# A change to a kernel

A Trainium2 kernel in raw Bass. Each change is traced through the code before it is run; then its result is given, and at the end why.

## The inputs

From the reference program:

~~~python
kernel_name = 'mk_decoder_postln_d1_seqx_r8_197fe4'
~~~

The reference program's inputs, by name, type and shape:

~~~text
x: float32 [16, 56, 256]
ctx_1024: float32 [16, 1500, 128]
L0_attn_Wq: float32 [16, 256, 16]
L0_attn_bq: float32 [16, 16]
L0_attn_Wk: float32 [16, 256, 16]
L0_attn_bk: float32 [16, 16]
L0_attn_Wv: float32 [16, 256, 16]
L0_attn_bv: float32 [16, 16]
L0_attn_Wo: float32 [256, 256]
L0_attn_bo: float32 [256]
L0_xattn_Wq: float32 [256, 2048]
L0_xattn_Wk: float32 [128, 2048]
L0_xattn_Wv: float32 [128, 2048]
L0_xattn_Wo: float32 [2048, 256]
L0_xattn_gq: float32 [128]
L0_xattn_gk: float32 [128]
L0_ffn_proj1: float32 [1024, 256]
L0_ffn_proj1_bias: float32 [1024]
L0_ffn_proj2: float32 [256, 1024]
L0_ffn_proj2_bias: float32 [256]
L0_ffn_gate_w: float32 [256, 8]
~~~

## The kernel

This version passes the check below. Parts that the changes do not touch are left out, as marked.

~~~python
import concourse.bass as bass
from concourse import mybir
from contextlib import ExitStack
F32 = mybir.dt.float32
F32R = mybir.dt.float32r
ALU = mybir.AluOpType
ACT = mybir.ActivationFunctionType
AX = mybir.AxisListType
B, T, E = 16, 56, 256
C, SK = 128, 1500
NH, HD = 16, 16
XH, XD = 16, 128
FF = 1024
P = 128
TOK = B * T
NT = TOK // P
EC = E // P
KT = 12
KP = SK // KT
UH = 8
UW = UH * T
# ... lines 22 to 25 left out
def overlay(nc, name, shape, dt=F32):
    with nc.sbuf_tensor(name, shape, dt) as t:
        return t
def rsqrt_refine(dve, link, y, a, t, gain=1.0):
# ... lines 30 to 33 left out
def linker(dve, sem):
    n = [0]
    def link(ins):
        n[0] += 1
        ins.then_inc(sem, 1)
        dve.wait_ge(sem, n[0])
    return link
def self_attention(nc, a, ident, gains, x_nat, xT, x1T_hi, x1T_lo, qo, wk_parts, xq_lo, vo_stored):
    ctx = ExitStack()
    with ctx:
        def sb(name, shape, dt=F32):
            return ctx.enter_context(nc.sbuf_tensor(name, shape, dt))
        def sem(name):
            return ctx.enter_context(nc.semaphore(name))
        PAIRS = B // 2
        NP = 4
        wq = sb("sa_wq", [P, EC, E])
        wk = sb("sa_wk", [P, EC, E])
        wv = sb("sa_wv", [P, EC, E])
        wo = wk
        bias = sb("sa_bias", [P, 3, EC])
        bo = sb("sa_bo", [P, E])
# ... lines 56 to 59 left out
        vbd = sb("sa_vbd", [P, B, NH // 2, 2 * HD])
        probs = sb("sa_probs", [P, NP, NH, 64])
# ... lines 62 to 64 left out
        stat = sb("sa_stat", [P, NT, 6])
        mv = sb("sa_mv", [P, NT, 2])
        rmax = sb("sa_rmax", [P, NP, NH])
        rsum = sb("sa_rsum", [P, 2, NH])
        lna = sb("sa_lna", [P, NT])
        lnl = sb("sa_lnl", [P, NT])
        lny = sb("sa_lny", [P, NT])
        lnt = sb("sa_lnt", [P, NT])
        ps = ctx.enter_context(nc.psum_tensor("sa_ps", [P, 8, 512], F32))
        scratch = qo[:, :, :].rearrange("p h t -> p (h t)")
        xwvT = scratch[:, 0:XH * C].rearrange("p (h c) -> p h c", h=XH)
        xwo = scratch[:, XH * C:XH * (C + E)].rearrange("p (h e) -> p h e", h=XH)
        vo = scratch[:, XH * (C + E):XH * (C + 2 * E)]
        xwq = scratch[:, XH * (C + 2 * E):XH * (C + 2 * E) + EC * XH * XD]
        xq_hi = wk_parts[:, :, :].rearrange("p s n -> p (s n)")
        WQ_PART = EC * XH * XD // PAIRS
        q_loaded, v_loaded, bias_loaded, ident_loaded, x_loaded, o_loaded, xvo_loaded, xwq_loaded = (
# ... lines 82 to 88 stand in the diff
        qT_mm, kT_mm, v_mm, qT_ready, kT_ready, v_low, v_high = (
            sem("sa_qT_mm"), sem("sa_kT_mm"), sem("sa_v_mm"), sem("sa_qT_ready"), sem("sa_kT_ready"),
            sem("sa_v_low"), sem("sa_v_high"))
        s_mm, s_masked, max_ready, shifted, exped, sum_ready, normed = (
            sem("sa_s_mm"), sem("sa_s_masked"), sem("sa_max_ready"), sem("sa_shifted"), sem("sa_exped"),
            sem("sa_sum_ready"), sem("sa_normed"))
        pT_mm, pT_ready, y_mm, yT_ready = sem("sa_pT_mm"), sem("sa_pT_ready"), sem("sa_y_mm"), sem("sa_yT_ready")
# ... lines 96 to 101 left out
        GROUPS = (0, 4), (4, NT)
        block = ctx.enter_context(nc.Block())
        @block.sync
        def _(sp):
# ... lines 106 to 118 left out
            sp.wait_ge(vo_ready, XH // 4)
            half = XH * E // 2
            sp.dma_start(a.vo.rearrange("p h e -> p (h e)")[:, 0:half], vo[:, 0:half]).then_inc(vo_stored, 16)
            sp.wait_ge(vo_ready, XH // 2)
            sp.dma_start(a.vo.rearrange("p h e -> p (h e)")[:, half:], vo[:, half:]).then_inc(vo_stored, 16)
        @block.gpsimd
        def _(pool):
            pool.memset(qT[:, :, TOK:TOK + 8], 0.0).then_inc(cleared, 1)
            pool.memset(vbd[:, :, :, :], 0.0).then_inc(cleared, 1)
            pool.memset(probs[:, :, :, :], 0.0).then_inc(cleared, 1)
# ... lines 129 to 141 left out
            for p in range(PAIRS):
# ... lines 143 to 148 left out
                if p >= 5:
                    for n in ((0, 1, 2), (3, 4), (5, 6))[p - 5]:
                        pool.tensor_tensor(x_nat[:, n, :], x_nat[:, n, :], bo[:, :], ALU.add).then_inc(xb_ready, 1)
        @block.scalar
        def _(act):
# ... lines 154 to 176 left out
            def take_pT(p):
                act.wait_ge(pT_mm, p + 1)
                if p >= 2:
                    act.wait_ge(y_mm, p - 1)
                act.activation(pT[:, p % 2, :, :], ps[:, 0:2, :].rearrange("p k (g q) -> p (k g) q", q=P),
                               ACT.Copy).then_inc(pT_ready, 1)
            def take_y(p):
                act.wait_ge(y_mm, p + 1)
                for i in range(EC):
                    act.activation(yT[:, i, 2 * p * T:2 * (p + 1) * T], ps[:, 2 + p % 2, i * 128:i * 128 + 2 * T],
                                   ACT.Identity, bias=bias[:, 2, i:i + 1]).then_inc(yT_ready, 1)
            def take_vo(m):
                act.wait_ge(vo_mm, m + 1)
                act.activation(vo[:, m * 2 * E:(m + 1) * 2 * E], ps[:, 6 + m % 2, :], ACT.Copy).then_inc(vo_ready, 1)
            def table(g):
                tiles = slice(*GROUPS[g])
# ... lines 193 to 196 left out
            def x1T_high(n):
                act.wait_ge(x1T_mm, n + 1)
                act.activation(x1T_hi[:, :, n * P:(n + 1) * P],
                               ps[:, n % 4, 0:EC * P].rearrange("p (k t) -> p k t", k=EC),
# ... lines 201 to 206 left out
            for p in range(PAIRS):
# ... lines 208 to 212 left out
                part = slice(p * WQ_PART, (p + 1) * WQ_PART)
                act.activation(xq_hi[:, part], xwq[:, part], ACT.Copy).then_inc(xq_hi_ready, 1)
                for m in VO_BESIDE.get(p, ()):
# ... lines 216 to 228 stand in the diff
        @block.vector
        def _(dve):
            link = linker(dve, dve_chain)
            dve.memset(pT[:, 0, 0:4, :], 0.0).then_inc(warm_set, 1)
            dve.wait_ge(bias_loaded, 48)
            for m in range(4):
                i, n = divmod(m, 2)
                dve.wait_ge(kT_mm, m + 1)
                for par in range(2):
                    dve.tensor_scalar(kT2[:, i, par, n * UW:(n + 1) * UW], ps[:, 4 + m, 0:UW],
                                      bias[:, 1, i:i + 1], parity[:, par:par + 1],
                                      ALU.add, ALU.mult).then_inc(kT_ready, 1)
            def take_v(m):
                dve.wait_ge(v_mm, m + 1)
                dve.tensor_copy(vbd[64:64 + T, 4 * m:4 * m + 4, :, HD:2 * HD],
                                ps[64:64 + T, m, :].rearrange("p (b g d) -> p b g d", b=4, d=HD)
                                ).then_inc(v_high, 1)
            def head_rows(p):
# ... lines 247 to 251 left out
                for i in range(EC):
                    for o in range(2):
                        col = 2 * T * i + T * o
                        dve.scalar_tensor_tensor(
                            probs[:, p % NP, 8 * i + o:8 * i + 8:2, 0:T], ps[:, 4:8, col:col + T], HD ** -0.5,
                            causal[:, :].unsqueeze(1).broadcast_to([P, 4, T]), ALU.mult, ALU.add
                        ).then_inc(s_masked, 1)
                dve.wait_ge(s_masked, 4 * (p + 1))
                dve.tensor_reduce(rmax[:, p % NP, :], probs[:, p % NP, :, 0:T], AX.X, ALU.max).then_inc(max_ready, 1)
# ... lines 261 to 266 left out
            def stats(n):
                dve.wait_ge(o_mm, n + 1)
                dve.wait_ge(xb_ready, n + 1)
                link(dve.tensor_tensor(z[:, n, :], ps[:, 4 + n % 2, 0:E], z[:, n, :], ALU.add))
                link(dve.bn_stats(stat[:, n, :], z[:, n, :]))
                dve.bn_aggr(mv[:, n, :], stat[:, n, :]).then_inc(stat_ready, 1)
            def variances(g):
                tiles = slice(*GROUPS[g])
                dve.wait_ge(stat_ready, tiles.stop)
                dve.tensor_scalar(lna[:, tiles], mv[:, tiles, 1], LN_EPS, None, ALU.add).then_inc(ln_table, 1)
# ... lines 277 to 322 left out
        def _(pe):
# ... lines 324 to 327 left out
            for w, base, done in ((wq, 0, qT_mm), (wk, 4, kT_mm)):
                if w is wk:
                    pe.wait_ge(k_loaded, 16)
                for m in range(4):
# ... lines 332 to 335 left out
                    mm.then_inc(done, 1)
# ... lines 337 to 377 left out
            def weigh(p):
# ... lines 379 to 387 left out
                mm.then_inc(y_mm, 1)
# ... lines 389 to 399 left out
            def project_vo(m):
                if m == 0:
                    pe.wait_ge(xvo_loaded, 32)
                    pe.wait_ge(s_masked, 4 * PAIRS)
                if m >= 2:
                    pe.wait_ge(vo_ready, m - 1)
                for h in (2 * m, 2 * m + 1):
                    mm = pe.matmul(ps[:, 6 + m % 2, (h % 2) * E:(h % 2 + 1) * E], xwvT[:, h, :], xwo[:, h, :],
                                   start=True, stop=True)
                mm.then_inc(vo_mm, 1)
            def turn_x1(n):
                pe.wait_ge(x1_ready, n + 1)
                if n == 0:
                    pe.wait_ge(yT_ready, 2 * PAIRS)
                if n >= 4:
                    pe.wait_ge(lo_ready, n - 3)
                for k in range(EC):
                    mm = pe.transpose(ps[:, n % 4, k * P:(k + 1) * P], z[:, n, k * P:(k + 1) * P], ident[:, :])
                mm.then_inc(x1T_mm, 1)
# ... lines 419 to 422 left out
            for p in range(PAIRS):
# ... lines 424 to 429 left out
                    project_out(n)
                for m in VO_BESIDE.get(p, ()):
                    project_vo(m)
# ... lines 433 to 444 stand in the diff
def query_path(nc, a, ident, gains, x1T_hi, x1T_lo, qo, wk_parts, xq_lo, wk_in, ctxT_in, wk_loaded, ctxT_loaded,
               x_nat, vo_stored):
    ctx = ExitStack()
    with ctx:
        def sb(name, shape, dt=F32):
            return ctx.enter_context(nc.sbuf_tensor(name, shape, dt))
        def sem(name):
            return ctx.enter_context(nc.semaphore(name))
        QH = 4
        wq_hi = wk_parts
        wq_lo = xq_lo[:, :].rearrange("p (k n) -> p k n", k=EC)
        wkT = sb("xq_wkT", [P, XH, C])
# ... lines 457 to 464 left out
        ps = ctx.enter_context(nc.psum_tensor("xq_ps", [P, 8, 512], F32))
        wkT_loaded = [sem(f"xq_wkT_loaded{i}") for i in range(XH // QH)]
        x1_stored, gains_ready = sem("xq_x1_stored"), sem("xq_gains_ready")
        q_mm, squared, mean_ready, table_ready, qn_ready, dve_chain, act_chain = (
# ... lines 469 to 473 left out
        V = (XH // QH) * NT
        TURN_LAG, QP_LAG = 2, 3
        @block.sync
        def _(sp):
            for i in range(XH // QH):
                heads = slice(i * QH, (i + 1) * QH)
                sp.dma_start(wkT[:, heads, :], a.xk_wT.rearrange("(h d) c -> d h c", d=XD)[:, heads, :]
                             ).then_inc(wkT_loaded[i], 16)
            sp.dma_start(a.x1.rearrange("(n p) e -> p n e", p=P), x_nat[:, :, :]).then_inc(x1_stored, 16)
            sp.dma_start(wk_in, a.xk_w).then_inc(wk_loaded, 16)
            for b in range(2):
                sp.dma_start(ctxT_in[:, b, :, :].rearrange("c t p -> c (t p)"), a.ctxT[b]
                             ).then_inc(ctxT_loaded[b], 16)
# ... lines 487 to 525 left out
        def _(act):
            act.wait_ge(gains_ready, 1)
            for v in range(V + TURN_LAG):
                if v < V:
# ... lines 530 to 532 left out
                    act.activation(sq[:, v % 2, :], ps[:, v % 4, :], ACT.Square).then_inc(squared, 1)
# ... lines 534 to 546 left out
        def _(dve):
            link = linker(dve, dve_chain)
            dve.tensor_tensor(gqk[:, :], gains[:, 0:1], gains[:, 1:2], ALU.mult).then_inc(gains_ready, 1)
            for v in range(V + QP_LAG):
                i = v % 2
                if v < V:
                    dve.wait_ge(squared, v + 1)
# ... lines 554 to 556 left out
                if v >= QP_LAG:
# ... lines 558 to 562 left out
                    dve.tensor_copy(qo[:, QH * quarter:QH * (quarter + 1), n * P:(n + 1) * P],
                                    ps[:, 6 + w % 2, :].rearrange("p (g t) -> p g t", g=QH)).then_inc(qp_ready, 1)
# ... lines 565 to 572 left out
class Phase:
# ... lines 574 to 583 left out
    def within(self, first, last):
        return self.b is None or first <= self.b <= last
# ... lines 586 to 588 left out
def each_phase(eng, body, loop_end):
# ... lines 590 to 594 left out
    for b in range(loop_end, B + 1):
# ... lines 596 to 598 left out
        eng.wait_ge(s, value)
STEPS = 2 * KT
SHIFT_LAG = KT + 2
DEN_LAG = SHIFT_LAG + 1
# ... lines 603 to 608 stand in the diff
    if ph.b is not None:
        u = 2 * ph.b + h
        return KT * u + t + (u - 2 + (t > TD) if u >= 2 else 0)
    return ph.at(2 * (KT + 1), (KT + 1) * h + t - 2 + (t > TD))
def pos_d(ph, h):
    if ph.b is not None:
        u = 2 * ph.b + h
        return min(KT * u + TD + 1, STEPS * B) + u - 2
    return ph.at(2 * (KT + 1), (KT + 1) * h + TD - 1)
def bank_s(ph, j):
    h, t = divmod(j, KT)
# ... lines 620 to 622 left out
def closes(ph, j):
    return j % KT == TD and (ph.b is None or 2 <= 2 * ph.b + j // KT <= 2 * B + 1)
def lagged(ph, j, lag):
    y = j - lag
    return y if ph.b is None or 0 <= STEPS * ph.b + y < STEPS * B else None
def vector_shifts(ph, y):
# ... lines 629 to 634 stand in the diff
    if j % 4 or not ph.within(-1, 14):
        return None
# ... lines 637 to 643 stand in the diff
            return ctx.enter_context(nc.sbuf_tensor(name, shape, dt))
        def sem(name):
            return ctx.enter_context(nc.semaphore(name))
        wk_hi, wk_lo = wk_parts[:, 0, :], wk_parts[:, 1, :]
# ... lines 648 to 650 left out
        q_hi = sb("xa_q_hi", [P, 2, UH, T], F32R)
        q_lo = sb("xa_q_lo", [P, 2, UH, T], F32R)
        scores = sb("xa_scores", [P, STEPS, UH, T])
# ... lines 654 to 660 left out
        ss = sb("xa_ss", [KP, KT, XH])
        lg = sb("xa_lg", [KP, KT, XH])
        nt = sb("xa_nt", [KP, KT, XH])
        rk = sb("xa_rk", [KP, 2, KT, XH])
        ones = sb("xa_ones", [KP, P])
        spare = sb("xa_spare", [KP, 1])
        k_ps = ctx.enter_context(nc.psum_tensor("xa_k_ps", [P, 2, 2, 512], F32))
        s_ps = ctx.enter_context(nc.psum_tensor("xa_s_ps", [P, 2, 512], F32))
        o_ps = ctx.enter_context(nc.psum_tensor("xa_o_ps", [P, 2, 512], F32))
        def score_slot(j):
            return scores[0:KP, j % STEPS, :, :].rearrange("p h q -> p (h q)")
        def squares(ph, j):
            if ph.b == -1:
                return scores[0:KP, KT + 4 * (j % 2):KT + 4 * (j % 2) + 3, :, :].rearrange("p s h q -> p (s h q)")[:, 0:UH * XD]
# ... lines 675 to 680 left out
        k_done, squared, summed = sem("xa_k_done"), sem("xa_squared"), sem("xa_summed")
# ... lines 682 to 692 left out
        def add_den(eng, ph, y):
            hy = (y // KT) % 2
            wait(eng, exp_done, ph.at(STEPS, y + 1))
# ... lines 696 to 701 left out
            else:
                wait(eng, den_done, ph.at(STEPS, y))
# ... lines 704 to 706 left out
        def _(sp):
            def load_ctxT(ph):
                src = a.ctxT[ph.b] if ph.b is not None else a.ctxT[bass.ds(ph.at(1, 0), 1)].rearrange("o c k -> (o c) k")
                sp.dma_start(ctxT_in[:, ph.parity(), :, :].rearrange("c t p -> c (t p)"), src
                             ).then_inc(ctxT_loaded[ph.parity()], 16)
# ... lines 712 to 716 left out
            def body(ph):
                if ph.within(-1, 14):
                    wait(sp, pv_done, ph.at(STEPS, 0))
# ... lines 720 to 724 left out
                if ph.b == B - 1:
                    sp.wait_ge(k_done, STEPS * B)
                    sp.dma_start(vo[:, :, :], a.vo).then_inc(vo_loaded, 16)
            each_phase(sp, body, 12)
        @block.gpsimd
        def _(pool):
            pool.memset(ones[:, :], 1.0).then_inc(ones_set, 1)
            pool.wait_ge(ones_set, 1)
            def q_low(ph, h):
                pool.wait_ge(qhi_ready, ph.at(2, h + 1))
                pool.tensor_tensor(q_lo[:, h, :, :], qo[:, UH * h:UH * h + UH, ph.tokens()],
                                   q_hi[:, h, :, :].bitcast(F32), ALU.subtract).then_inc(qlo_ready, 1)
            def body(ph):
# ... lines 738 to 740 left out
                for j in range(STEPS):
                    h, t = divmod(j, KT)
                    y = lagged(ph, j, SHIFT_LAG)
                    if y is not None and not vector_shifts(ph, y):
                        if y % KT == 0:
                            pool.wait_ge(gmax_ready, ph.at(2, y // KT + 1))
                        if ph.b == B - 1:
                            pool.wait_ge(shift_done, ph.at(STEPS, y))
                        wait(pool, exp_done, ph.at(STEPS, y - 1))
# ... lines 750 to 754 left out
                    if ph.within(0, 15) and t == KT - 1:
                        wait(pool, max_done, ph.at(2 * (KT - 1), (KT - 1) * (h + 1)))
                        wait(pool, shift_done, ph.at(STEPS, KT * (h - 1)))
# ... lines 758 to 764 left out
        def _(act):
            def q_high(ph, h):
                act.activation(q_hi[:, h, :, :], qo[:, UH * h:UH * h + UH, ph.tokens()], ACT.Copy
                               ).then_inc(qhi_ready, 1)
            def split_high(ph, c):
                i = ph.parity()
                act.wait_ge(ctxT_loaded[i], 16 * (ph.b // 2 + 1) if ph.b is not None else
# ... lines 772 to 776 left out
            def body(ph):
                for j in range(STEPS):
                    h, t = divmod(j, KT)
                    if ph.within(-1, 14):
                        wait(act, k_done, ph.at(STEPS, STEPS + j + 1))
                        wait(act, summed, ph.at(STEPS, STEPS + j - 1))
                        k_cols = k_ps[0:KP, j % 2, :, :].rearrange("p k n -> p (k n)")
                        for g in range(vector_heads(ph), UH):
                            head = UH * (j % 2) + g
# ... lines 786 to 788 left out
                        act.activation(squares(ph, j), k_cols[:, 0:vector_heads(ph) * XD], ACT.Square
                                       ).then_inc(squared, 1)
# ... lines 791 to 801 left out
                    if y is not None:
                        wait(act, shift_done, ph.at(STEPS, y + 1))
                        wait(act, pv_done, ph.at(STEPS, y - NPR + 1))
                        wait(act, den_done, ph.at(STEPS, y - NPR + 1))
                        act.activation(probs[0:KP, y % NPR, :], shifted[:, y % 2, :], ACT.Exp).then_inc(exp_done, 1)
# ... lines 807 to 814 left out
                    if t == 4 and ph.within(0, 15) and not (ph.b == 15 and h == 1):
                        if h == 1:
                            act.wait_ge(s_done, pos_s(ph, KT - 1) + 1)
                        elif ph.b != 0:
                            act.wait_ge(s_done, pos_s(ph.shift(-1), STEPS - 1) + 1)
                        q_high(ph.shift(h), 1 - h)
            act.wait_ge(wk_loaded, 16)
            split_high(Phase(0), 0)
            for c in range(4):
                part = slice(c * 512, (c + 1) * 512)
                act.activation(wk_hi[:, part], wk_in[:, part], ACT.Copy).then_inc(wk_hi_ready, 1)
# ... lines 826 to 828 left out
        def _(dve):
# ... lines 830 to 834 left out
            def body(ph):
                for j in range(STEPS):
                    h, t = divmod(j, KT)
                    if ph.within(0, 15):
# ... lines 839 to 841 left out
                        wait(dve, shift_done, ph.at(STEPS, j - STEPS + 1))
                        dve.tensor_tensor(scores[0:KP, j, :, :],
                                          s_ps[0:KP, bank_s(ph, j), 0:UW].rearrange("p (g q) -> p g q", q=T),
                                          rk[:, ph.parity(), t, UH * h:UH * h + UH].unsqueeze(2)
                                          .broadcast_to([KP, UH, T]), ALU.mult).then_inc(s_taken, 1)
                    if (ph.within(-1, 14) and j >= 1) or (ph.within(0, 15) and j == 0):
                        i = (j - 1) % STEPS
                        of = ph if j >= 1 else ph.shift(-1)
                        dve.wait_ge(squared, ph.at(STEPS, STEPS + j))
# ... lines 851 to 863 left out
                    for step, ahead, g in ((13, 1, slice(0, 6)), (1, 0, slice(6, 12))):
# ... lines 865 to 867 left out
                        if j == step:
                            dve.wait_ge(summed, ph.at(STEPS, STEPS + KT if ahead else STEPS))
                            dve.tensor_scalar(ss[:, g, :], ss[:, g, :], 1.0 / XD, RMS_EPS, ALU.mult, ALU.add
                                              ).then_inc(mean_ready, 1)
                        if j == step + 1:
                            dve.wait_ge(table_ready, ph.at(2, n))
                            count = [0]
                            def link(ins):
                                count[0] += 1
                                ins.then_inc(newton, 1)
                                dve.wait_ge(newton, ph.at(6, 3 * (n - 1) + count[0]))
# ... lines 879 to 881 left out
                    if y is not None and vector_shifts(ph, y):
                        if y % KT == 0:
                            dve.wait_ge(gmax_ready, ph.at(2, y // KT + 1))
                        dve.wait_ge(shift_done, ph.at(STEPS, y))
                        dve.wait_ge(exp_done, ph.at(STEPS, y - 1))
# ... lines 887 to 891 left out
                    if closes(ph, j):
# ... lines 893 to 899 left out
                        dve.wait_ge(pv_done, ph.at(STEPS, KT * (h - 1)))
# ... lines 901 to 907 left out
            dve.wait_ge(wk_loaded, 16)
# ... lines 909 to 916 left out
        def _(pe):
# ... lines 918 to 927 left out
            def body(ph):
                for j in range(STEPS):
                    h, t = divmod(j, KT)
                    if ph.within(-1, 14):
# ... lines 932 to 934 left out
                        wait(pe, squared, ph.at(STEPS, STEPS + j - 1))
# ... lines 936 to 945 left out
                    if closes(ph, j):
                        pe.wait_ge(den_done, ph.at(STEPS, KT * (h - 1)))
# ... lines 948 to 953 left out
                    if y is not None:
                        ty, hy, of = y % KT, (y // KT) % 2, ph.shift(y // STEPS)
                        if ty == 0:
                            wait(pe, o_taken, ph.at(2, y // KT - 1))
                            if hy == 0:
                                pe.wait_ge(nat_loaded[of.parity()], 16 * (of.b // 2 + 1) if of.b is not None else
                                           of.pair * 16 + 16 * (of.i // 2 + 1))
# ... lines 961 to 969 stand in the diff
            return ctx.enter_context(nc.sbuf_tensor(name, shape, dt))
        def sem(name):
            return ctx.enter_context(nc.semaphore(name))
        FC = FF // P
        NHB = 4
        vo_hi = sb("om_vo_hi", [P, XH, E], F32R)
        q_hi = sb("om_q_hi", [P, 4, UH, P], F32R)
        q_lo = sb("om_q_lo", [P, 4, UH, P], F32R)
        w1_hi = sb("om_w1_hi", [P, EC, FF], F32R)
        w1 = overlay(nc, "om_w1", [P, EC, FF])
        w1_lo = sb("om_w1_lo", [P, EC, FF], F32R)
        w2_hi = sb("om_w2_hi", [P, FC, E], F32R)
        w2 = overlay(nc, "om_w2", [P, FC, E])
        w2_lo = sb("om_w2_lo", [P, FC, E], F32R)
        b1 = sb("om_b1", [P, FC])
        b2 = sb("om_b2", [P, E])
        ident = sb("om_ident", [P, P])
        x1 = sb("om_x1", [P, NT, E])
        z = sb("om_z", [P, NT, E])
        x2T_hi = sb("om_x2T_hi", [P, EC, TOK], F32R)
        x2T_lo = sb("om_x2T_lo", [P, EC, TOK], F32R)
        xb = sb("om_xb", [P, NT, E])
        h_in = sb("om_h", [P, NHB, UW])
        stat = sb("om_stat", [P, NT, 6])
        mv = sb("om_mv", [P, NT, 2])
        lna = sb("om_lna", [P, 2, NT])
        lnl = sb("om_lnl", [P, 2, NT])
        lny = sb("om_lny", [P, 2, NT])
        lnt = sb("om_lnt", [P, 2, NT])
        ps = ctx.enter_context(nc.psum_tensor("om_ps", [P, 8, 512], F32))
        x1_loaded, w_loaded, b_loaded = sem("om_x1_loaded"), sem("om_w_loaded"), sem("om_b_loaded")
# ... lines 1001 to 1004 left out
        z_mm, stat_ready, ln_a, ln_l, ln_y, x2_ready, xb_ready = (
            sem("om_z_mm"), sem("om_stat_ready"), sem("om_ln_a"),
            sem("om_ln_l"), sem("om_ln_y"), sem("om_x2_ready"), sem("om_xb_ready"))
        x2T_mm, x2T_hi_ready, x2T_lo_ready, h_mm, h_ready, h_hi_ready, h_lo_ready, y_mm, out_ready, stored, dve_chain = (
# ... lines 1009 to 1011 left out
        GROUPS = ((0, 4), (4, 7)), ((0, 4), (4, 6), (6, 7))
        TURN_BEFORE = 3
        HALF_TILES = (4, NT)
# ... lines 1015 to 1018 left out
        def _(sp):
            sp.dma_start(x1[:, :, :], a.x1.rearrange("(n p) e -> p n e", p=P)).then_inc(x1_loaded, 16)
            sp.dma_start(ident[:, :], a.ident).then_inc(x1_loaded, 16)
            sp.dma_start(w1[:, :, :], a.w1T.rearrange("(k p) f -> p k f", p=P)).then_inc(w_loaded, 16)
            sp.dma_start(w2[:, :, :], a.w2T.rearrange("(k p) e -> p k e", p=P)).then_inc(w_loaded, 16)
            sp.dma_start(b1[:, :], a.b1).then_inc(b_loaded, 16)
            sp.dma_start(b2[:, :], a.b2.partition_broadcast(P)).then_inc(b_loaded, 16)
            for n in range(NT):
                sp.wait_ge(out_ready, n + 1)
# ... lines 1028 to 1034 stand in the diff
                m, g = (2 * n + h // UH) % 4, slice(h % UH, h % UH + heads)
# ... lines 1036 to 1042 stand in the diff
                              vo_hi[:, 2 * c:2 * c + 2, :].bitcast(F32), ALU.subtract).then_inc(vo_lo_ready[c % 2], 1)
        @block.gpsimd
        def _(pool):
            for c in range(1, XH // 2, 2):
                vo_low(pool, c)
            for i, (w, hi, lo) in enumerate(((w1, w1_hi, w1_lo), (w2, w2_hi, w2_lo))):
                pool.wait_ge(w_hi_ready, i + 1)
                pool.tensor_tensor(lo[:, :, :], w[:, :, :], hi[:, :, :].bitcast(F32), ALU.subtract).then_inc(w_lo_ready, 1)
            pool.wait_ge(b_loaded, 32)
            for n in range(NT):
                pool.wait_ge(x2_ready, n + 1)
                pool.tensor_tensor(xb[:, n, :], z[:, n, :], b2[:, :], ALU.add).then_inc(xb_ready, 1)
        @block.scalar
# ... lines 1056 to 1065 stand in the diff
            def table(i, g, count):
                tiles = slice(*GROUPS[i][g])
                act.wait_ge(ln_a, count)
                act.activation(lnl[:, i, tiles], lna[:, i, tiles], ACT.Ln).then_inc(ln_l, 1)
                act.wait_ge(ln_l, count)
                act.activation(lny[:, i, tiles], lnl[:, i, tiles], ACT.Exp, scale=-0.5).then_inc(ln_y, 1)
            def x2T_high(n):
                act.wait_ge(x2T_mm, n + 1)
# ... lines 1074 to 1087 stand in the diff
                x2T_high(n)
            table(0, 1, 2)
            act.wait_ge(b_loaded, 32)
            for m in range(2 * FC):
                n, f = divmod(m, FC)
                if m == TURN_BEFORE:
                    for tile in range(4, NT):
# ... lines 1095 to 1098 left out
                act.activation(h_in[:, m % NHB, :], ps[:, 2 + m % 4, 0:UW], ACT.Gelu,
# ... lines 1100 to 1103 left out
                if m == 0:
                    act.wait_ge(q_lo_ready, q_piece_count(NT - 1, XH - 1))
                act.activation(hT_hi[:, f, n * UW:(n + 1) * UW], h_in[:, m % NHB, :], ACT.Copy
# ... lines 1107 to 1111 left out
        def _(dve):
            link = linker(dve, dve_chain)
            def q_low(n):
# ... lines 1115 to 1125 stand in the diff
                tiles = slice(*GROUPS[i][g])
                dve.wait_ge(stat_ready, NT * i + tiles.stop)
                dve.tensor_scalar(lna[:, i, tiles], mv[:, tiles, 1], LN_EPS, None, ALU.add).then_inc(ln_a, 1)
            def normalise(i, g, count):
                tiles = slice(*GROUPS[i][g])
                dve.wait_ge(ln_a, count)
                dve.wait_ge(ln_y, count)
                link(rsqrt_refine(dve, link, lny[:, i, tiles], lna[:, i, tiles], lnt[:, i, tiles]))
                for n in range(*GROUPS[i][g]):
                    dve.tensor_scalar(z[:, n, :], z[:, n, :], mv[:, n, 0:1], lny[:, i, n:n + 1],
                                      ALU.subtract, ALU.mult).then_inc(out_ready if i else x2_ready, 1)
            def x2T_low(n):
                dve.wait_ge(x2T_hi_ready, n + 1)
# ... lines 1139 to 1152 stand in the diff
                    normalise(0, 0, 1)
                if n == 5:
                    for tile in range(0, 4):
                        x2T_low(tile)
            variances(0, 1, 2)
            normalise(0, 1, 2)
            for m in range(2 * FC):
                n, f = divmod(m, FC)
                if m == TURN_BEFORE:
                    for tile in range(4, NT):
                        x2T_low(tile)
                if m % 2:
                    dve.wait_ge(h_ready, m + 1)
                    link(dve.tensor_copy(hT_hi[:, f, n * UW:(n + 1) * UW], h_in[:, m % NHB, :]))
                else:
                    dve.wait_ge(h_hi_ready, m // 2 + 1)
                dve.tensor_tensor(hT_lo[:, f, n * UW:(n + 1) * UW], h_in[:, m % NHB, :],
# ... lines 1170 to 1176 stand in the diff
                        normalise(1, g, 3 + g)
        @block.tensor
        def _(pe):
            def three(out, l_hi, l_lo, r_hi, r_lo, first, last):
                pe.matmul(out, l_hi, r_hi, start=first, stop=False)
# ... lines 1182 to 1194 stand in the diff
                               vo_hi[:, h, :], vo_lo[:, h, :], h == 0, h == XH - 1)
                mm.then_inc(z_mm, 1)
            def turn(n):
                pe.wait_ge(x2_ready, n + 1)
                if n == 4:
                    pe.wait_ge(x2T_lo_ready, 2)
                for k in range(EC):
                    mm = pe.transpose(ps[:, turn_bank(n), k * P:(k + 1) * P], z[:, n, k * P:(k + 1) * P], ident[:, :])
                mm.then_inc(x2T_mm, 1)
            def up(n):
# ... lines 1205 to 1208 left out
                for f in range(FC):
                    m = n * FC + f
                    if m == TURN_BEFORE:
                        for tile in range(4, NT):
# ... lines 1213 to 1215 left out
                    for k in range(EC):
                        cols = slice(n * UW, (n + 1) * UW)
                        mm = three(ps[:, 2 + m % 4, 0:UW], w1_hi[:, k, f * P:(f + 1) * P],
# ... lines 1219 to 1225 stand in the diff
                turn(n)
            project_out(NT - 1)
            up(0)
            up(1)
            for n in range(NT):
                pe.wait_ge(h_lo_ready, FC if n < 3 else 2 * FC)
                if n >= 4:
                    pe.wait_ge(stat_ready, NT + n - 3)
                rows = slice(n * P, (n + 1) * P)
                for f in range(FC):
                    mm = three(ps[:, (6, 7, 0, 1)[n % 4], 0:E], hT_hi[:, f, rows], hT_lo[:, f, rows],
                               w2_hi[:, f, :], w2_lo[:, f, :], f == 0, f == FC - 1)
                mm.then_inc(y_mm, 1)
# ... lines 1239 to 1244 stand in the diff
            qo = ctx.enter_context(nc.sbuf_tensor("qo", [P, XH, TOK], F32))
            vo = overlay(nc, "vo", [P, XH, E])
            wk_parts = ctx.enter_context(nc.sbuf_tensor("wk_parts", [P, 2, XH * XD], F32R))
            ctxT_in = ctx.enter_context(nc.sbuf_tensor("ctxT_in", [P, 2, KT, KP], F32))
            probs = ctx.enter_context(nc.sbuf_tensor("probs", [P, NPR, UW], F32))
            wk_in = probs[:, :, :].rearrange("p n q -> p (n q)")[:, 0:XH * XD]
            wk_loaded = ctx.enter_context(nc.semaphore("wk_loaded"))
            ctxT_loaded = [ctx.enter_context(nc.semaphore(f"ctxT_loaded{i}")) for i in range(2)]
            vo_stored = ctx.enter_context(nc.semaphore("vo_stored"))
            xT = overlay(nc, "xT", [P, EC, TOK])
            with nc.sbuf_tensor("x1T_lo", [P, EC, TOK], F32R) as x1T_lo, \
                    nc.sbuf_tensor("x1T_hi", [P, EC, TOK], F32R) as x1T_hi, \
                    nc.sbuf_tensor("xq_lo", [P, EC * XH * XD], F32R) as xq_lo, \
                    nc.sbuf_tensor("x_nat", [P, NT, E], F32) as x_nat, \
                    nc.sbuf_tensor("ident", [P, P], F32) as ident, nc.sbuf_tensor("gains", [P, 2], F32) as gains:
# ... lines 1260 to 1270 stand in the diff
    from concourse.bass_utils import run_bass_kernel_spmd
    g = {k: np.asarray(v) for k, v in inputs.items()}
    def heads_in(w):
        return w.transpose(1, 0, 2).reshape(E, NH * HD)
# ... lines 1275 to 1278 left out
    x = g["x"].reshape(TOK, E)
    ctx = g["ctx_1024"]
    host = {
# ... lines 1282 to 1284 left out
        "ctxT": ctx.reshape(B, KP, KT, C).transpose(0, 3, 2, 1).reshape(B, C, SK),
# ... lines 1286 to 1305 left out
    a.x1 = nc.dram_tensor("x1_scratch", (TOK, E), F32, kind="Internal").ap()
    a.vo = nc.dram_tensor("vo_scratch", (P, XH, E), F32, kind="Internal").ap()
# ... lines 1308 to 1310 left out
~~~

## The check

Each version is built for the chip and then run in the instruction-level simulator with its race detector on. The run must end, and the outputs must be finite and agree with the reference within bounds. A version can fail by a data race, a semaphore race, a deadlock, NaN or inf, wrong values, a read of memory that it has not written, or a refusal by the build. The simulator fills memory that was never written with NaN and refuses most reads of bytes that still belong to an earlier tile.

## Change 1, to the kernel above

~~~diff
--- before.py
+++ after.py
@@ -82,7 +82,7 @@
             sem("sa_q_loaded"), sem("sa_v_loaded"), sem("sa_bias_loaded"), sem("sa_ident_loaded"),
             sem("sa_x_loaded"), sem("sa_o_loaded"), sem("sa_xvo_loaded"), sem("sa_xwq_loaded"))
         WARM = 3
-        VO_BESIDE = {5: (0, 1), 6: (2, 3), 7: (4,)}
+        VO_BESIDE = {5: (0, 1), 6: (2, 3)}
         OUT_BESIDE = {6: (0, 1), 7: (2, 3)}
         warm_set, k_loaded = sem("sa_warm_set"), sem("sa_k_loaded")
         cleared, xb_ready = sem("sa_cleared"), sem("sa_xb_ready")
@@ -216,13 +216,14 @@
                     take_vo(m)
             table(0)
             take_y(PAIRS - 1)
+            take_vo(4)
             take_vo(5)
             x1T_high(0)
             x1T_high(1)
-            take_vo(6)
             table(1)
             x1T_high(2)
             x1T_high(3)
+            take_vo(6)
             take_vo(7)
             for n in range(*GROUPS[1]):
                 x1T_high(n)
@@ -433,12 +434,11 @@
             weigh(PAIRS - 1)
             for n in range(4, NT):
                 project_out(n)
+            project_vo(4)
             project_vo(5)
-            turn_x1(0)
-            turn_x1(1)
+            for n in range(*GROUPS[0]):
+                turn_x1(n)
             project_vo(6)
-            turn_x1(2)
-            turn_x1(3)
             project_vo(7)
             for n in range(*GROUPS[1]):
                 turn_x1(n)
@@ -603,6 +603,7 @@
 PV_LAG = SHIFT_LAG + 3
 TD = 5
 NPR = 6
+EARLY = 2
 WH = 6
 def pos_s(ph, j):
     h, t = divmod(j, KT)
@@ -629,6 +630,16 @@
     return ph.b is not None and (ph.b == B - 1 and y % 4 != 3 or ph.b == B)
 def vector_adds(ph, y):
     return ph.b is not None and ph.b == B and y % 2 == 1
+def early_products(ph, j):
+    if ph.b == B - 1 and j >= 4:
+        first, last = j - 4, j - 3
+    elif ph.b == B and j % 2 == 0 and j <= 16:
+        first, last = STEPS - 4 + j // 2, STEPS - 3 + j // 2
+    elif ph.b == B and j == 17:
+        first, last = STEPS + 5, EARLY * XH
+    else:
+        return []
+    return [divmod(i, XH) for i in range(first, last)]
 def vector_heads(ph):
     return UH if ph.b == -1 else WH
 def split_at(ph, j):
@@ -637,7 +648,8 @@
     if j == 20:
         return (2, 0) if ph.within(-1, 13) else None
     return (1, j // 4 + 1)
-def cross_attention(nc, a, qo, wk_parts, ctxT_in, probs, wk_in, wk_loaded, ctxT_loaded, vo, vo_loaded):
+def cross_attention(nc, a, qo, wk_parts, ctxT_in, probs, wk_in, wk_loaded, ctxT_loaded, vo, vo_loaded,
+                    early_ps):
     ctx = ExitStack()
     with ctx:
         def sb(name, shape, dt=F32):
@@ -961,9 +973,15 @@
                         wait(pe, exp_done, ph.at(STEPS, y + 1))
                         pe.matmul(o_ps[:, hy, 0:UW], ctx_nat[:, of.parity(), ty, :], probs[0:KP, y % NPR, :],
                                   start=(ty == 0), stop=(ty == KT - 1)).then_inc(pv_done, 1)
+                    for n, head in early_products(ph, j):
+                        if n == 0 and head == 0:
+                            pe.wait_ge(vo_loaded, 16)
+                            pe.wait_ge(squared, STEPS * B)
+                        pe.matmul(early_ps[:, n, 0:E], qo[:, head, n * P:(n + 1) * P], vo[:, head, :],
+                                  start=(head == 0), stop=(head == XH - 1))
             pe.wait_ge(ones_set, 1)
             each_phase(pe, body, 14)
-def output_and_mlp(nc, a, qo, hT_hi, hT_lo, vo, vo_lo, vo_loaded):
+def output_and_mlp(nc, a, qo, hT_hi, hT_lo, vo, vo_lo, early_ps):
     ctx = ExitStack()
     with ctx:
         def sb(name, shape, dt=F32):
@@ -1028,7 +1046,7 @@
                 sp.dma_start(a.out[n * P:(n + 1) * P, :], z[:, n, :]).then_inc(stored, 16)
             sp.wait_ge(stored, 16 * NT)
         def q_pieces(n):
-            heads = UH if n else UH // 2
+            heads = UH if n > EARLY else UH // 2
             out = []
             for piece in range(XH // heads):
                 h = piece * heads
@@ -1036,7 +1054,7 @@
                 out.append((q_hi[:, m, g, :], q_lo[:, m, g, :], qo[:, h:h + heads, n * P:(n + 1) * P], piece))
             return out
         def q_piece_count(n, h):
-            return 2 * n + 3 + h // UH if n else h // (UH // 2) + 1
+            return 2 * (n - EARLY) + 3 + h // UH if n > EARLY else h // (UH // 2) + 1
         def vo_low(eng, c):
             eng.wait_ge(vo_hi_ready, c + 1)
             eng.tensor_tensor(vo_lo[:, 2 * c:2 * c + 2, :], vo[:, 2 * c:2 * c + 2, :],
@@ -1056,10 +1074,10 @@
         def _(act):
             def q_high(n):
                 for hi, _, src, piece in q_pieces(n):
-                    if n >= 2:
-                        act.wait_ge(z_mm, n - 1)
+                    if n >= EARLY + 2:
+                        act.wait_ge(z_mm, n - EARLY - 1)
                     act.activation(hi, src, ACT.Copy).then_inc(q_hi_ready, 1)
-                    if n == 0:
+                    if n == EARLY:
                         for c in (2 * piece, 2 * piece + 1):
                             act.activation(vo_hi[:, 2 * c:2 * c + 2, :], vo[:, 2 * c:2 * c + 2, :],
                                            ACT.Copy).then_inc(vo_hi_ready, 1)
@@ -1074,14 +1092,11 @@
                 act.activation(x2T_hi[:, :, n * P:(n + 1) * P],
                                ps[:, turn_bank(n), 0:EC * P].rearrange("p (k t) -> p k t", k=EC),
                                ACT.Copy).then_inc(x2T_hi_ready, 1)
-            act.wait_ge(vo_loaded, 16)
-            q_high(0)
-            q_high(1)
-            for n in range(2, NT):
+            for n in range(EARLY, NT):
                 q_high(n)
-                if n in (3, 4):
+                if n in (EARLY + 2, EARLY + 3):
                     act.wait_ge(w_loaded, 32)
-                    w, hi = ((w1, w1_hi), (w2, w2_hi))[n - 3]
+                    w, hi = ((w1, w1_hi), (w2, w2_hi))[n - EARLY - 2]
                     act.activation(hi[:, :, :], w[:, :, :], ACT.Copy).then_inc(w_hi_ready, 1)
             table(0, 0, 1)
             for n in range(0, 4):
@@ -1115,11 +1130,10 @@
                 for hi, lo, src, piece in q_pieces(n):
                     dve.wait_ge(q_hi_ready, q_piece_count(n, 0) + piece)
                     dve.tensor_tensor(lo, src, hi.bitcast(F32), ALU.subtract).then_inc(q_lo_ready, 1)
-                    if n == 0:
+                    if n == EARLY:
                         vo_low(dve, 2 * piece)
-            def stats(i, n, bank, done, other):
-                dve.wait_ge(done, n + 1)
-                link(dve.tensor_tensor(z[:, n, :], ps[:, bank, 0:E], other[:, n, :], ALU.add))
+            def stats(i, n, sums, other):
+                link(dve.tensor_tensor(z[:, n, :], sums, other[:, n, :], ALU.add))
                 link(dve.bn_stats(stat[:, n, :], z[:, n, :]))
                 dve.bn_aggr(mv[:, n, :], stat[:, n, :]).then_inc(stat_ready, 1)
             def variances(i, g, count):
@@ -1139,14 +1153,16 @@
                 dve.tensor_tensor(x2T_lo[:, :, n * P:(n + 1) * P],
                                   ps[:, turn_bank(n), 0:EC * P].rearrange("p (k t) -> p k t", k=EC),
                                   x2T_hi[:, :, n * P:(n + 1) * P].bitcast(F32), ALU.subtract).then_inc(x2T_lo_ready, 1)
-            q_low(0)
-            q_low(1)
-            for n in range(NT):
+            q_low(EARLY)
+            q_low(EARLY + 1)
+            dve.wait_ge(x1_loaded, 32)
+            for n in range(EARLY):
+                stats(0, n, early_ps[:, n, 0:E], x1)
+            for n in range(EARLY, NT):
                 if n + 2 < NT:
                     q_low(n + 2)
-                if n == 0:
-                    dve.wait_ge(x1_loaded, 32)
-                stats(0, n, 4 + n % 4, z_mm, x1)
+                dve.wait_ge(z_mm, n - EARLY + 1)
+                stats(0, n, ps[:, 4 + n % 4, 0:E], x1)
                 if n == 3:
                     variances(0, 0, 1)
                 if n == 4:
@@ -1170,7 +1186,8 @@
                                   hT_hi[:, f, n * UW:(n + 1) * UW].bitcast(F32), ALU.subtract).then_inc(h_lo_ready, 1)
             for n in range(NT):
                 dve.wait_ge(xb_ready, n + 1)
-                stats(1, n, (6, 7, 0, 1)[n % 4], y_mm, xb)
+                dve.wait_ge(y_mm, n + 1)
+                stats(1, n, ps[:, (6, 7, 0, 1)[n % 4], 0:E], xb)
                 for g in range(3):
                     if n == GROUPS[1][g][1] - 1:
                         variances(1, g, 3 + g)
@@ -1182,13 +1199,13 @@
                 pe.matmul(out, l_hi, r_lo, start=False, stop=False)
                 return pe.matmul(out, l_lo, r_hi, start=False, stop=last)
             def project_out(n):
-                if n >= 4:
+                if n >= EARLY + 4:
                     pe.wait_ge(stat_ready, n - 3)
                 for h in range(XH):
                     if h % (UH // 2) == 0:
                         pe.wait_ge(q_hi_ready, q_piece_count(n, h))
                         pe.wait_ge(q_lo_ready, q_piece_count(n, h))
-                    if n == 0:
+                    if n == EARLY:
                         pe.wait_ge(vo_lo_ready[(h // 2) % 2], h // 4 + 1)
                     m = (2 * n + h // UH) % 4
                     mm = three(ps[:, 4 + n % 4, 0:E], q_hi[:, m, h % UH, :], q_lo[:, m, h % UH, :],
@@ -1219,7 +1236,7 @@
                                    w1_lo[:, k, f * P:(f + 1) * P], x2T_hi[:, k, cols], x2T_lo[:, k, cols],
                                    k == 0, k == EC - 1)
                     mm.then_inc(h_mm, 1)
-            for n in range(NT - 1):
+            for n in range(EARLY, NT - 1):
                 project_out(n)
             pe.wait_ge(x1_loaded, 32)
             for n in range(4):
@@ -1239,6 +1256,8 @@
 class Arrays:
     pass
 def program(nc, a):
+    with nc.psum_tensor("early_ps", [P, EARLY, 512], F32) as early_ps:
+        pass
     with ExitStack() as outer:
         vo_loaded = outer.enter_context(nc.semaphore("vo_loaded"))
         with ExitStack() as ctx:
@@ -1260,11 +1279,12 @@
                 self_attention(nc, a, ident, gains, x_nat, xT, x1T_hi, x1T_lo, qo, wk_parts, xq_lo, vo_stored)
                 query_path(nc, a, ident, gains, x1T_hi, x1T_lo, qo, wk_parts, xq_lo, wk_in, ctxT_in, wk_loaded,
                            ctxT_loaded, x_nat, vo_stored)
-            cross_attention(nc, a, qo, wk_parts, ctxT_in, probs, wk_in, wk_loaded, ctxT_loaded, vo, vo_loaded)
+            cross_attention(nc, a, qo, wk_parts, ctxT_in, probs, wk_in, wk_loaded, ctxT_loaded, vo, vo_loaded,
+                            early_ps)
         hT_hi = outer.enter_context(nc.sbuf_tensor("hT_hi", [P, FF // P, TOK], F32R))
         hT_lo = outer.enter_context(nc.sbuf_tensor("hT_lo", [P, FF // P, TOK], F32R))
         vo_lo = outer.enter_context(nc.sbuf_tensor("vo_lo", [P, XH, E], F32R))
-        output_and_mlp(nc, a, qo, hT_hi, hT_lo, vo, vo_lo, vo_loaded)
+        output_and_mlp(nc, a, qo, hT_hi, hT_lo, vo, vo_lo, early_ps)
 def kernel(**inputs):
     import numpy as np
     import concourse.bacc as bacc
~~~

### Trace

1. The diff in order.
 - `VO_BESIDE` loses entry 7. ACT and PE tails of `self_attention` move vo 4 and vo 6 (bank 6, `vo_mm`, `vo_ready`).
 - `EARLY = 2` and `early_products` are new.
 - Cross-attention PE gains fp32 matmuls into `early_ps[:, n, 0:E]`, with waits on `vo_loaded` and `squared`.
 - `q_pieces`, `q_piece_count`, `q_high`, `q_low` and `project_out` start at tile 2, so `z_mm` counts shift by 2.
 - ACT loses its `vo_loaded` wait.
 - `stats` takes its operand directly, and its wait moves to callers.
 - `early_ps`, `[P, 2, 512]`, is allocated and released before everything else.

2. Does the vo reordering deadlock? PE now runs `weigh(7)`, out 4 to 6, vo 4, vo 5, turns 0 to 3, vo 6, vo 7. ACT runs `table(0)`, `take_y(7)`, vo 4, vo 5, high 0, high 1, `table(1)`, high 2, high 3, vo 6, vo 7.
 - PE vo 4 waits `vo_ready` 3, met by takes 0 to 3 beside p=5 and 6. Vo 5 waits 4, also met.
 - Turns 0 to 3 wait for `x1_ready` and `yT_ready` 16, both reachable after `table(0)` and `take_y(7)`.
 - Vo 6 waits 5 and vo 7 waits 6; ACT performs takes 4 and 5 before any later PE product is needed.
 - `table(1)` still stands between high 1 and high 2, so DVE's requirement there is unchanged. DVE's tail order is not printed, but no new edge is placed before `table(1)`.

3. Are banks 6 and 7 safe there? Vo 4 reuses bank 6 after `vo_ready` 3, meaning take 2 ended. Vo 6 reuses it after 5, meaning take 4 ended. Vo 5 and vo 7 follow likewise on bank 7. Turns use banks 0 to 3 and out products use 4 and 5. SP's thresholds 4 and 8 still name the first four and all eight pieces. No overlap appears.

4. Are the 32 early products complete? In phase 15, j=4 gives index 0, (0,0); j=23 gives 19, (1,3). In phase 16, even j from 0 to 16 gives 20 to 28; j=17 gives 29, 30, 31. Every index appears once, ascending. Head 0 starts and head 15 stops each tile. PE unrolls from 14 and `each_phase` reaches B, so both phases have a concrete `b`; loop phases have None and return an empty list. The loop sits beside `if y is not None`, so j=17 is not gated by the lagged y.

5. Which banks does `early_ps` hold, and who used them? It is allocated first and released, so it names banks 0 and 1, those of `k_ps[:, 0]`. Their reader is ACT's Square over `k_cols`. Key steps run through phase 14, 24 each for 16 batches: `STEPS * B` = 384. DVE's phase 15, j=0 wait is `at(24, 24)` = 360 + 24 = 384, the same final count. PE waits that value at (0,0), so all key reads have ended. `s_ps` is banks 4 and 5, `o_ps` 6 and 7. The Trainium skill's PSUM page says a starting matmul clears only the bank it writes; interleaved score and value groups in other banks keep their partial sums.

6. Are the matmul inputs written? `vo` lies right after `qo`, over `wk_parts`: 16*256*4 = 16384 bytes against 2*2048*4 = 16384. SP loads it after `k_done` 384, when the key weights are dead. PE waits `vo_loaded` 16, a full DMA count. `qo` columns 0 to 255 belong to batches 0 to 4. At phase 15 PE has waited `o_taken` for batches far later, while current writes use columns from about 784 up. The writing line is not printed, but the distance is ten batches. Operands are fp32 in SBUF, 128 by 128 and 128 by 256, output within one bank; legal.

7. Can the two new PE waits hang? `squared` 384 comes from ACT at phase 14, j=23, dependent only on PE work already issued. The vo DMA is issued in SP's unrolled phase 15 after `k_done` 384, also behind PE. No cycle.

8. Does the last unsignalled matmul reach DVE in the next function? The j=17 matmuls carry no increment, and `stats` on tiles 0 and 1 has no `z_mm` wait. A Block ends between them. The printed ACT code already reads `qo`, written by other engines in the previous block, without a semaphore of the new function; the handoff uses the block boundary. The same boundary carries PE's `vo_loaded` wait to ACT, whose wait was removed. The boundary's implementation is unprinted, so this keeps some risk.

9. Who overwrites banks 0 and 1 afterward? `project_out` uses `4 + n % 4`: 6, 7, 4, 5, 6 for tiles 2 to 6. The turns wait `x2_ready`, which follows `variances(0, 0, 1)` and its `stat_ready` 4. DVE's early reads are counts 1 and 2, so they have ended. Up products come after the turns.

10. Check the shifted counts. Tile 2 has four pieces, 1 to 4; tile 3 has 5 and 6; tile 6 has 11 and 12. Total 4 + 2*4 = 12, matching ACT's m=0 guard before `hT_hi` overwrites `qo`. Slots: tile 2 uses 0, 1; tile 3 uses 2, 3; tile 4 reuses 0, 1 after `z_mm` 1, which is tile 2; tile 6 waits 3, which is tile 4. Bank 6 is reused by tile 6 after `stat_ready` 3, which includes tile 2. The `vo_hi` chunks 0 to 7 and both `vo_lo` counters are produced at tile 2, where PE waits for them.

11. Does the output loop deadlock? DVE lowers tiles 2 and 3, does stats 0 and 1, lowers 4, waits `z_mm` 1; lowers 5, waits 2; lowers 6, waits 3. ACT's tile 6 needs `z_mm` 3, which needs q_lo of tile 4, produced earlier. `table(0, 0, 1)` then feeds `normalise` at n=4, then turns 0 to 3. At n=5 DVE waits `z_mm` 4, issued before the turns; tile 6 needs 5, issued after. `w_hi` conversion indexes n-4 = 0, 1. The y stage waits `y_mm` n+1, preserving its old condition.

12. Forecast: every traced count meets its target. The riskiest new access is PE writing banks 0 and 1 under `early_ps`, closed by `pe.wait_ge(squared, STEPS * B)`. The remaining exposure is the block-boundary handoff of `early_ps`, which the kernel already uses for `qo`. A pass is expected.

Verdict before the run: it passes the check (chance of passing: 86 in 100).

### Result

The version passed the check.

## Why change 1 passed

A near version read memory that it had not written, or went out of bounds:

~~~text
RuntimeError: Attempt to read data for psum tensor om_ps (id: 6) accessed memory that's potentially conflicting with
  - xa_k_ps (line 678, 
~~~

From that version to this one (the hunks that bear on the fault; 6 others are left out):

~~~diff
--- before.py
+++ after.py
@@ -1188,5 +1187,6 @@
             for n in range(NT):
                 dve.wait_ge(xb_ready, n + 1)
-                stats(1, n, (6, 7, 0, 1)[n % 4], y_mm, n + 1, xb)
+                dve.wait_ge(y_mm, n + 1)
+                stats(1, n, ps[:, (6, 7, 0, 1)[n % 4], 0:E], xb)
                 for g in range(3):
                     if n == GROUPS[1][g][1] - 1:
@@ -1257,4 +1257,6 @@
     pass
 def program(nc, a):
+    with nc.psum_tensor("early_ps", [P, EARLY, 512], F32) as early_ps:
+        pass
     with ExitStack() as outer:
         vo_loaded = outer.enter_context(nc.semaphore("vo_loaded"))
~~~

The riskiest spot is the pair of finished sums, for tiles 0 and 1, that crosses from `cross_attention` to `output_and_mlp` through PSUM. PE writes them as `early_ps[:, n, 0:E]`, and DVE reads them as `stats(0, n, early_ps[:, n, 0:E], x1)`. Both sides use one tensor, reserved and released first in `program`.

The near version had no `early_ps` tensor. Its lines that wrote and read the early sums are not printed, but its message refuses a read of `om_ps` whose memory conflicts with `xa_k_ps`. The deciding rule comes from the message: the simulator refuses most reads of bytes that still belong to one tensor as data of a later tensor laid over them. The shared name prevents this.

The new name also aliases live key banks. `pe.wait_ge(squared, STEPS * B)` holds PE until 384 square steps are done, so the key products there have been read. `pe.wait_ge(vo_loaded, 16)` covers the moving operand `vo`, since the Trainium skill's DMA page says that only the full 16 means landed data. Later products in `om_ps` banks 0 and 1 come after the two `stats` reads, through `stat_ready` and `x2_ready`. The 32 early products occur once each, 16 per tile.

On a chip. No chip run of this version is shown, and a pass in the simulator leaves that open.

The trace in hindsight. The forecast was right. Step 5 with step 8 decided it, but the trace never stated the ownership rule on which the shared name rests.

Step 7 is false: "dependent only on PE work already issued". ACT at phase 14, j=23 also waits `summed` 382, and its stream waits on `shift_done`.

Step 9 is false: "Up products come after the turns". Tiles 4 to 6 are handled at `TURN_BEFORE` = 3, so likely three up products precede those turns; their banks are 2 to 4, so banks 0 and 1 are untouched.

Step 8 rested on the unprinted block boundary; the pass settles that handoff for the simulator. Step 2 rested on DVE's unprinted tail, and step 6 on an unprinted `qo` write.

To carry over. When a PSUM result is carried from one function's tensors to the next, check that it is written and read under the same tensor, and that the earlier users of those banks have finished before the first write.
